# A change to a kernel

A Trainium2 kernel in raw Bass. Each change is traced through the code before it is run; then its result is given, and at the end why.

## The inputs

The reference program's inputs, by name, type and shape:

~~~text
x: float32 [16, 128, 256]
ctx_1024: float32 [16, 128, 256]
L0_xattn_w_q: float32 [256, 256]
L0_xattn_w_kv: float32 [256, 32]
L0_xattn_w_concat: float32 [256, 256]
L0_ffn_attn_nw: float32 [256]
L0_ffn_attn_nb: float32 [256]
L0_ffn_wg: float32 [256, 8]
L0_ffn_inter_w: float32 [8, 256, 1024]
L0_ffn_inter_b: float32 [8, 1024]
L0_ffn_output_w: float32 [8, 1024, 256]
L0_ffn_output_b: float32 [8, 256]
L0_ffn_res_inter_w: float32 [256, 1024]
L0_ffn_res_inter_b: float32 [1024]
L0_ffn_res_output_w: float32 [1024, 256]
L0_ffn_res_output_b: float32 [256]
L0_ffn_res_coef: float32 [256, 2]
~~~

## The kernel

This version passes the check below. Parts that the changes do not touch are left out, as marked.

~~~python
import concourse.bass as bass
from concourse import mybir
from contextlib import ExitStack
def xattn_moe_ffn_kernel(nc, x, ctx, w_q, w_kv, w_c, nw, nb, wg, inter_w, inter_b, output_w, output_b,
                         res_inter_w, res_inter_b, res_output_w, res_output_b, res_coef, out):
    f32 = mybir.dt.float32
    f32r = mybir.dt.float32r
    bf16 = mybir.dt.bfloat16
    f16 = mybir.dt.float16
    u32 = mybir.dt.uint32
    ALU = mybir.AluOpType
    ACT = mybir.ActivationFunctionType
    AX = mybir.AxisListType.X
    P = 128
    NBATCH, L, D = x.shape
    S = NBATCH * L
    DH = w_kv.shape[1] // 2
    NH = D // DH
    E, _, F = inter_w.shape
    KC = D // P
    FC = F // P
    T = 2
    UT = T * P
    U = S // UT
    CAP = -(-S // E)
    assert CAP == UT and L == P and KC == 2
    N = U + E
    REP = 6
    QPART = (0, 0, 0, 1, 1, 2)
    KPART = (0, 1, 2, 0, 1, 0)
    KS = REP * DH
    VW = 3 * DH + 1
    NG = E + 2
    SCALE = float(DH) ** -0.5
    ROW = D + 2
    R_RES, R_NW, R_NB = E * FC, E * FC + FC, E * FC + FC + KC
    NVEC = R_NB + KC
    x_v = x.rearrange("(u t) p d -> u p t d", t=T)
    ctx_v = ctx.rearrange("(u t) p d -> u p t d", t=T)
    out_v = out.rearrange("(b p) d -> b p d", p=P)
    dram_q = nc.dram_tensor("dram_q", [2, 3, D, UT], bf16).ap()
    disp = nc.dram_tensor("dispatched", [E * CAP + S, ROW], f32).ap()
    plan = [("small", 0), ("ln1", 0), ("wload", 0)]
    def front(u):
        return [("xn", u), ("tr", u), ("qkv", u), ("vt", u), ("stack", u)]
    def scores(u):
        return [("A", u, 0), ("A", u, 1), ("M", u)]
    def back(u):
        return [("B", u, 0), ("B", u, 1), ("PV", u, 0), ("PV", u, 1), ("oT", u), ("proj", u), ("ln2", u)]
    def gate(u):
        return [("cT", u), ("lg", u), ("lgT", u), ("loc", u)]
    def mlp(n):
        return [("up", n, c) for c in range(FC // 2)]
    def down(n):
        return [("down", n, t) for t in range(T)]
    def split(j):
        return [("wsplit", j)] + ([("wload", j + 1)] if j + 1 < 2 * E + 2 else [])
    def merge(main, extra):
        merged, done = [], 0
        for i, step in enumerate(main):
            merged.append(step)
            upto = (i + 1) * len(extra) // len(main)
            merged += extra[done:upto]
            done = upto
        return merged
    plan += front(0) + [("ln1", 1)] + scores(0) + front(1) + split(0) + split(1)
    for u in range(U):
        attention = back(u)
        if u + 1 < U:
            attention += scores(u + 1)
        attention += gate(u)
        if u + 2 < U:
            attention += front(u + 2)
        plan += merge(attention, (mlp(u - 1) if u >= 1 else []) + (down(u - 2) if u >= 2 else []))
    plan += split(2)
    for n in range(U - 1, N):
        if n >= U:
            plan += [("ein", n - U)]
        plan += merge(mlp(n), down(n - 1))
        if n - U + 1 < E:
            j = 2 * (n - U + 1) + 2
            plan += (split(j) if j > 2 else []) + split(j + 1)
    plan += down(N - 1)
    plan += [("end", 0)]
    with ExitStack() as ex:
        def sb(name, shape, dt, stack=ex):
            return stack.enter_context(nc.sbuf_tensor(name, shape, dt))
        ident = sb("ident", [P, P], f32)
        tri = sb("tri", [P, P], bf16)
        ones = sb("ones", [P, P], bf16)
        past = sb("past", [P, NBATCH], f32)
# ... lines 92 to 114 left out
        slot = sb("slot", [P, NBATCH], u32)
        core = sb("core", [P, 2, T, ROW], f32)
        t32 = sb("t32", [P, KC, UT], f32)
        xin_hi = sb("xin_hi", [P, 2, KC, UT], f32r)
        xin_lo = sb("xin_lo", [P, 2, KC, UT], f32r)
        h32 = sb("h32", [P, 2, 2, UT], f32)
        h_hi = sb("h_hi", [P, 2, FC, UT], f32r)
        h_lo = sb("h_lo", [P, 2, FC, UT], f32r)
        dtmp = sb("dtmp", [P, 2, D], f32)
        raw = sb("raw", [P, 2048], f32)
        w1r_hi = sb("w1r_hi", [P, KC, F], f32r)
        w1r_lo = sb("w1r_lo", [P, KC, F], f32r)
        w2r_hi = sb("w2r_hi", [P, FC, D], f32r)
        w2r_lo = sb("w2r_lo", [P, FC, D], f32r)
        wg_raw = sb("wg_raw", [P, KC, NG], f32)
        wg_hi = sb("wg_hi", [P, KC, NG], f32r)
        wg_lo = sb("wg_lo", [P, KC, NG], f32r)
        lgs = sb("lgs", [NG, UT], f32)
        gmax = sb("gmax", [P, T, 2], f32)
# ... lines 134 to 138 left out
        before = sb("before", [P, T, E], bf16)
# ... lines 140 to 151 left out
        xn = sb("xn", [P, T, D], f32, att)
# ... lines 153 to 176 left out
        p_hi = sb("p_hi", [P, 2, NH, P], f16, att)
        p_lo = sb("p_lo", [P, 2, NH, P], f16, att)
        p32 = sb("p32", [P, 2, 4, P], f32, att)
        o_sum = sb("o_sum", [P, NH, DH], f32, att)
        o_rec = sb("o_rec", [P, NH], f32, att)
        o_rows = sb("o_rows", [P, T, D], f32, att)
        oT_hi = sb("oT_hi", [P, KC, UT], f32r, att)
        oT_lo = sb("oT_lo", [P, KC, UT], f32r, att)
        att.close()
        w1e_hi = sb("w1e_hi", [P, KC, F], f32r)
        w1e_lo = sb("w1e_lo", [P, KC, F], f32r)
        w2e_hi = sb("w2e_hi", [P, FC, D], f32r)
        w2e_lo = sb("w2e_lo", [P, FC, D], f32r)
        drow = sb("drow", [P, 2, T, ROW], f32)
        rowid = sb("rowid", [P, 2, T], u32)
        accg = sb("accg", [P, 2, T, D], f32)
        yrow = sb("yrow", [P, 2, D], f32)
        W1 = [(w1r_hi, w1r_lo), (w1e_hi, w1e_lo)]
        W2 = [(w2r_hi, w2r_lo), (w2e_hi, w2e_lo)]
        def wset(n):
            return 0 if n < U else (n - U + 1) % 2
        bank = [ex.enter_context(nc.psum_tensor(f"bank{i}", [P, 512], f32)) for i in range(4)]
        pv = ex.enter_context(nc.psum_tensor("pv", [P, NH, 64], f32))
        ubank = [ex.enter_context(nc.psum_tensor(f"ubank{i}", [P, 2, UT], f32)) for i in range(2)]
        mbank, sbank = bank[0:2], bank[2:4]
        sems = {}
        def sem(name):
            if name not in sems:
                sems[name] = ex.enter_context(nc.semaphore(name))
            return sems[name]
        FREED = {
# ... lines 208 to 216 left out
        USES = {"small": ["vec"], "tr": ["ctxT", "xT"], "qkv": ["q", "kv"], "vt": ["v"], "M": ["M"], "oT": ["oT"],
# ... lines 218 to 229 left out
        def _(sp):
            def small(_):
                sp.dma_start(xs[:, 0:T, :], x_v[0]).then_inc(sem("x_in0"), 16)
                sp.dma_start(ctxs[:, :, :], ctx_v[0]).then_inc(sem("ctx_in"), 16)
# ... lines 234 to 251 left out
                for b in range(E // 2):
                    sp.dma_start(disp[b * 2 * CAP:(b + 1) * 2 * CAP, :].rearrange("(t p) d -> p t d", p=P),
                                 zrow[:, :, :]).then_inc(sem("disp_zero"), 16)
                sp.dma_start(out[S:S + 2 * CAP, :].rearrange("(t p) d -> p t d", p=P), zrow[:, :, 0:D])\
                  .then_inc(sem("acc_out"), 16)
            def ctx_load(u):
                sp.wait_ge(sem("ctxT_done"), u)
                sp.dma_start(ctxs[:, :, :], ctx_v[u]).then_inc(sem("ctx_in"), 16)
            def wload(j):
                if j >= 1:
                    sp.wait_ge(sem("w_lo"), j)
                e = j // 2 - 1
                src1 = res_inter_w if j < 2 else inter_w[e]
                src2 = res_output_w if j < 2 else output_w[e]
                if j % 2 == 0:
                    sp.dma_start(raw[:, :].rearrange("p (k f) -> p k f", k=KC),
                                 src1.rearrange("(k p) f -> p k f", p=P)).then_inc(sem("raw_in"), 16)
                else:
                    sp.dma_start(raw[:, :].rearrange("p (c d) -> p c d", c=FC),
                                 src2.rearrange("(c p) d -> p c d", p=P)).then_inc(sem("raw_in"), 16)
            def stack(u):
                r = u % 2
                sp.wait_ge(sem("q_parts"), u + 1)
                if u >= 2:
                    sp.wait_ge(sem(f"stack_in{r}"), 12 * 16 * (u // 2))
                sp.dma_start(dram_q[r].rearrange("a (m p) t -> p a m t", p=P), qpart[:, :, :, :])\
                  .then_inc(sem("q_spill"), 16)
                sp.wait_ge(sem("k_parts"), u + 1)
                if u >= 2:
                    sp.wait_ge(sem("b_done"), 8 * (u - 1))
                for i, part in enumerate(KPART):
                    sp.dma_start(kstack[i * DH:(i + 1) * DH, r, :], kpart[:, part, :])\
                      .then_inc(sem(f"stack_in{r}"), 16)
                sp.wait_ge(sem("q_spill"), 16 * (u + 1))
                for i, part in enumerate(QPART):
                    sp.dma_start(qstack[i * DH:(i + 1) * DH, r, :, :],
                                 dram_q[r, part].rearrange("(h d) t -> d h t", d=DH))\
                      .then_inc(sem(f"stack_in{r}"), 16)
            def maxima(u):
                sp.wait_ge(sem("m_split"), u + 1)
                for b in range(T):
                    for part in range(2):
                        sp.dma_start(qstack[KS + part:KS + part + 1, u % 2, :, b * P:(b + 1) * P],
                                     nmax[b * NH:(b + 1) * NH, part, :]).then_inc(sem(f"m_in{u % 2}"), 16)
            def expert_in(e):
                if e == 0:
                    for r in range(2):
                        sp.wait_ge(sem(f"disp_in{r}"), 16 * T * U // 2)
                if e >= 2:
                    sp.wait_ge(sem("down_read"), T * (U + e - 1))
                sp.dma_start(outb[:, e % 2, :], output_b[e].partition_broadcast(P)).then_inc(sem(f"outb_in{e % 2}"), 16)
                sp.dma_start(drow[:, e % 2, :, :], disp[e * CAP:(e + 1) * CAP, :].rearrange("(t p) d -> p t d", p=P))\
                  .then_inc(sem(f"drow_in{e % 2}"), 16)
            def down(n, t):
                if n < U:
                    sp.wait_ge(sem("acc_ready"), T * n + t + 1)
                    sp.dma_start(out_v[T * n + t], xs[:, T * n + t, :]).then_inc(sem("acc_out"), 16)
            def end(_):
                sp.wait_ge(sem("acc_out"), 16 * (NBATCH + 1))
# ... lines 311 to 329 left out
        def _(pool):
            steps = [0]
            def own(ins):
                steps[0] += 1
                ins.then_inc(sem("pool_step"), 1)
                pool.wait_ge(sem("pool_step"), steps[0])
            def small(_):
                own(pool.memset(ident[:, :], 0.0))
                pool.affine_select(out=ident[:, :], in_=ident[:, :], compare_op=ALU.not_equal, fill=1.0, base=0,
# ... lines 339 to 354 left out
                pool.memset(zrow[:, :, D + 1], 0.0).then_inc(sem("zrow_ready"), 1)
            def ln1(part):
                a, b = (0, T) if part == 0 else (T, NBATCH)
                pool.wait_ge(sem("mhalf_ready"), 1)
                pool.wait_ge(sem("ln1_var"), part + 1)
                pool.tensor_tensor(rs1[:, a:b], va1[:, a:b], mhalf[:, a:b], ALU.pow).then_inc(sem("ln1_rs"), 1)
            def ln2(u):
                c = slice(T * u, T * u + T)
                pool.wait_ge(sem("ln2_var"), u + 1)
                own(pool.tensor_tensor(y1[:, c], va2[:, c], mhalf[:, c], ALU.pow))
                own(pool.tensor_tensor(ysq[:, c], y1[:, c], y1[:, c], ALU.mult))
                own(pool.tensor_tensor(ysq[:, c], ysq[:, c], mv2[:, c, 1], ALU.mult))
                own(pool.tensor_scalar(vr2[:, c], ysq[:, c], 1e-12, None, ALU.add))
                own(pool.tensor_tensor(y2[:, c], vr2[:, c], mhalf[:, c], ALU.pow))
                pool.tensor_scalar(oneplus[:, c], y1[:, c], 1.0, None, ALU.add).then_inc(sem("ln2_done"), 1)
                pool.tensor_tensor(mrs[:, c], y1[:, c], mv2[:, c, 0], ALU.mult).then_inc(sem("ln2_done"), 1)
                pool.tensor_tensor(cscale[:, c], y1[:, c], y2[:, c], ALU.mult).then_inc(sem("ln2_done"), 1)
            def wsplit(j):
                w = wset(0 if j < 2 else U + j // 2 - 1)
                hi, lo = (W1 if j % 2 == 0 else W2)[w]
                hi = hi[:, :, :].rearrange("p a b -> p (a b)")
                lo = lo[:, :, :].rearrange("p a b -> p (a b)")
                for q in range(4):
                    c = slice(512 * q, 512 * q + 512)
                    pool.wait_ge(sem("w_hi"), 4 * j + q + 1)
                    ins = pool.tensor_tensor(lo[:, c], raw[:, c], hi[:, c].bitcast(f32), ALU.subtract)
                ins.then_inc(sem("w_lo"), 1)
            def scatter(u):
                pool.wait_ge(sem("slot_ready"), u + 1)
                if u == 0:
                    pool.wait_ge(sem("disp_zero"), 16 * (E // 2))
                for t in range(T):
                    i = T * u + t
                    pool.indirect_dma_start(out=disp[:, :], in_=core[:, u % 2, t, :], in_offset=None,
                                            out_offset=bass.IndirectOffsetOnAxis(ap=slot[:, i:i + 1], axis=0))\
                        .then_inc(sem(f"disp_in{u % 2}"), 16)
            def expert_in(e):
                pool.wait_ge(sem("rowid_ready"), e + 1)
                if e == 0:
                    pool.wait_ge(sem("acc_out"), 16 * (NBATCH + 1))
                if e >= 2:
                    pool.wait_ge(sem("y_ready"), T * (e - 1))
                    for t in range(T):
                        pool.wait_ge(sem(f"y_out{t}"), 16 * (e - 1))
                for t in range(T):
                    pool.indirect_dma_start(out=accg[:, e % 2, t, :], in_=out[:, :], out_offset=None,
                                            in_offset=bass.IndirectOffsetOnAxis(ap=rowid[:, e % 2, t:t + 1], axis=0))\
                        .then_inc(sem(f"accg_in{e % 2}"), 16)
            def down(n, t):
                e = n - U
                if e < 0:
                    return
                pool.wait_ge(sem("y_ready"), T * e + t + 1)
                pool.indirect_dma_start(out=out[:, :], in_=yrow[:, t, :], in_offset=None,
                                        out_offset=bass.IndirectOffsetOnAxis(ap=rowid[:, e % 2, t:t + 1], axis=0))\
                    .then_inc(sem(f"y_out{t}"), 16)
            def end(_):
                for t in range(T):
                    pool.wait_ge(sem(f"y_out{t}"), 16 * E)
            for step in plan:
                kind, k = step[0], step[1:]
                if kind == "small":
                    small(*k)
                elif kind == "ln1":
                    ln1(*k)
                elif kind == "ln2":
                    ln2(*k)
                elif kind == "wsplit":
                    wsplit(*k)
                elif kind == "loc":
                    scatter(*k)
                elif kind == "ein":
                    expert_in(*k)
                elif kind == "down":
                    down(*k)
                elif kind == "end":
                    end(*k)
        @block.tensor
        def _(pe):
            def claim(*key):
                held_before = before_it[key]
                if held_before is not None:
                    name, value = FREED[held_before[0]]
                    pe.wait_ge(sem(name), value(*held_before[1:]))
                return mbank[place[key]]
            def transposes(dst, src, done):
                for kc in range(KC):
                    for t in range(T):
                        o = kc * UT + t * P
                        last = nc.tensor.transpose(dst[:, o:o + P], src[:, t, kc * P:(kc + 1) * P], ident[:, :])
                last.then_inc(sem(done), 1)
            def product3(dst, w_hi, w_lo, v_hi, v_lo):
                n = len(w_hi)
                for kc in range(n):
                    nc.tensor.matmul(dst, w_hi[kc], v_hi[kc], start=(kc == 0), stop=False)
                    nc.tensor.matmul(dst, w_hi[kc], v_lo[kc], start=False, stop=False)
                    last = nc.tensor.matmul(dst, w_lo[kc], v_hi[kc], start=False, stop=(kc == n - 1))
                return last
            def chunks(a, cols=slice(None)):
                return [a[:, kc, cols] for kc in range(KC)]
            def small(_):
                pe.wait_ge(sem("ident_ready"), 1)
                pe.wait_ge(sem("vec_in"), 64)
                b = claim("vec", 0)
                nc.tensor.transpose(b[:, 0:NVEC], vrow[0:NVEC, :], ident[0:NVEC, 0:NVEC]).then_inc(sem("vec_done"), 1)
            def tr(u):
                pe.wait_ge(sem("ctx_in"), 16 * (u + 1))
                transposes(claim("ctxT", u), ctxs, "ctxT_done")
                pe.wait_ge(sem("xn_ready"), u + 1)
                transposes(claim("xT", u), xn, "xT_done")
            def qkv(u):
                if u == 0:
                    pe.wait_ge(sem("smallw_lo"), 4)
                b = claim("q", u)
                pe.wait_ge(sem("x_split"), u + 1)
                for m in range(KC):
                    c = slice(m * P, (m + 1) * P)
# ... lines 472 to 474 left out
                b = claim("kv", u)
                pe.wait_ge(sem("ctx_split"), u + 1)
                product3(b[0:64, 0:UT], chunks(wkv_hi), chunks(wkv_lo), chunks(cT_hi), chunks(cT_lo))\
                    .then_inc(sem("kv_done"), 1)
            def vt(u):
                b = claim("v", u)
                pe.wait_ge(sem("vT_ready"), u + 1)
                for t in range(T):
                    last = nc.tensor.transpose(b[:, 32 * t:32 * t + 32], vT[32:64, t * P:(t + 1) * P],
                                               ident[32:64, 32:64])
                last.then_inc(sem("v_done"), 1)
            def score_max(u, b):
                r = u % 2
                if b == 0:
                    pe.wait_ge(sem(f"stack_in{r}"), 12 * 16 * (u // 2 + 1))
                for g in range(4):
                    i = 8 * u + 4 * b + g
                    s_free(i, u, "A")
                    for h in range(4):
                        last = nc.tensor.matmul(s_bank(i, u, "A")[:, h * P:(h + 1) * P],
                                                qstack[0:KS, r, 4 * g + h, b * P:(b + 1) * P],
                                                kstack[0:KS, r, b * P:(b + 1) * P], start=True, stop=True)
                    last.then_inc(sem("a_done"), 1)
            def s_bank(i, u, kind):
                return sbank[i % 2]
            def s_free(i, u, kind):
                prev = s_prev[(kind, i)]
                if prev is not None:
                    pe.wait_ge(sem("a_read" if prev[0] == "A" else "b_exp"), prev[1] + 1)
            def max_rows(u):
                b = claim("M", u)
                pe.wait_ge(sem("a_read"), 8 * (u + 1))
                nc.tensor.transpose(b[0:T * NH, 0:P], smax[:, :], ident[:, :]).then_inc(sem("m_done"), 1)
            def scores_T(u, b):
                r = u % 2
                if b == 0:
                    pe.wait_ge(sem(f"m_in{r}"), 4 * 16 * (u // 2 + 1))
                for g in range(4):
                    i = 8 * u + 4 * b + g
                    s_free(i, u, "B")
                    nc.tensor.matmul(s_bank(i, u, "B")[:, :], kstack[:, r, b * P:(b + 1) * P],
                                     qstack[:, r, 4 * g:4 * g + 4, b * P:(b + 1) * P], start=True, stop=True)\
                        .then_inc(sem("b_done"), 1)
            def weigh(u, b):
                i = T * u + b
                pe.wait_ge(sem("v_parts"), u + 1)
                pe.wait_ge(sem("p_lo"), 4 * (i + 1))
                if i >= 1:
                    pe.wait_ge(sem("o_ready"), i)
                for h in range(NH):
                    nc.tensor.matmul(pv[:, h, 0:VW], p_hi[:, i % 2, h, :], vparts[:, u % 2, b, :],
                                     start=True, stop=False)
                    last = nc.tensor.matmul(pv[:, h, 0:VW], p_lo[:, i % 2, h, :], vparts[:, u % 2, b, :],
                                            start=False, stop=True)
                last.then_inc(sem("pv_done"), 1)
            def oT(u):
                b = claim("oT", u)
                pe.wait_ge(sem("o_ready"), T * (u + 1))
                transposes(b, o_rows, "oT_done")
            def proj(u):
                b = claim("proj", u)
                pe.wait_ge(sem("oT_split"), u + 1)
                for t in range(T):
                    c = slice(t * P, (t + 1) * P)
                    last = product3(b[:, t * D:(t + 1) * D], chunks(oT_hi, c), chunks(oT_lo, c),
                                    chunks(wc_hi), chunks(wc_lo))
                last.then_inc(sem("proj_done"), 1)
            def cT(u):
                b = claim("cT", u)
                pe.wait_ge(sem("core_ready"), u + 1)
                transposes(b, core[:, u % 2, :, 0:D], "cT_done")
            def lg(u):
                b = claim("lg", u)
                pe.wait_ge(sem("xin_lo"), u + 1)
                product3(b[0:NG, 0:UT], chunks(wg_hi), chunks(wg_lo), chunks(xin_hi[:, u % 2, :, :]),
                         chunks(xin_lo[:, u % 2, :, :])).then_inc(sem("lg_done"), 1)
            def lgT(u):
                b = claim("lgT", u)
                pe.wait_ge(sem("lg_copied"), u + 1)
                for t in range(T):
                    last = nc.tensor.transpose(b[:, t * NG:(t + 1) * NG], lgs[0:NG, t * P:(t + 1) * P],
                                               ident[0:NG, 0:NG])
                last.then_inc(sem("lgT_done"), 1)
            def loc(u):
                b = claim("loc", u)
                if u == 0:
                    pe.wait_ge(sem("route_const"), 6)
                pe.wait_ge(sem("onehot_ready"), u + 1)
                for t in range(T):
                    o = b[:, t * E:(t + 1) * E]
                    nc.tensor.matmul(o, tri[:, :], onehot[:, t, :], start=True, stop=False)
                    last = nc.tensor.matmul(o, ones[:, :], before[:, t, :], start=False, stop=True)
                last.then_inc(sem("loc_done"), 1)
            def ein(e):
                b = claim("cT", U + e)
                pe.wait_ge(sem(f"drow_in{e % 2}"), 16 * (e // 2 + 1))
                transposes(b, drow[:, e % 2, :, 0:D], "cT_done")
            def up(n, c2):
                i = (FC // 2) * n + c2
                w_hi, w_lo = W1[wset(n)]
                if c2 == 0:
                    pe.wait_ge(sem("xin_lo"), n + 1)
                    pe.wait_ge(sem("w_lo"), 1 if n < U else 2 * (n - U) + 3)
                if i >= 2:
                    pe.wait_ge(sem("gelu_done"), 2 * (i - 1))
                v_hi, v_lo = chunks(xin_hi[:, n % 2, :, :]), chunks(xin_lo[:, n % 2, :, :])
                for j in range(2):
                    c = slice((2 * c2 + j) * P, (2 * c2 + j + 1) * P)
                    last = product3(ubank[i % 2][:, j, :], chunks(w_hi, c), chunks(w_lo, c), v_hi, v_lo)
                last.then_inc(sem("up_done"), 1)
            def down(n, t):
                b = claim("down", n, t)
                w_hi, w_lo = W2[wset(n)]
                if t == 0:
                    pe.wait_ge(sem("h_lo"), (FC // 2) * (n + 1))
                    pe.wait_ge(sem("w_lo"), 2 if n < U else 2 * (n - U) + 4)
                c = slice(t * P, (t + 1) * P)
                product3(b[:, 0:D], [h_hi[:, n % 2, f, c] for f in range(FC)],
                         [h_lo[:, n % 2, f, c] for f in range(FC)],
                         [w_hi[:, f, :] for f in range(FC)], [w_lo[:, f, :] for f in range(FC)])\
                    .then_inc(sem("down_done"), 1)
            s_prev, s_order = {}, []
            for step in plan:
                if step[0] in ("A", "B"):
                    for g in range(4):
# ... lines 600 to 609 left out
        def _(act):
            def copy(dst, src, scale=1.0):
                return nc.scalar.activation(dst, src, ACT.Copy, scale=scale)
            def small(_):
                act.wait_ge(sem("small_in"), 16 * 6)
                act.wait_ge(sem("wkv_zero"), 1)
                for hi, rw in ((wq_hi, wq_raw), (wkv_hi, wkv_raw), (wc_hi, wc_raw), (wg_hi, wg_raw)):
                    copy(hi[:, :, :], rw[:, :, :]).then_inc(sem("smallw_hi"), 1)
            def tr(u):
                act.wait_ge(sem("ctxT_done"), u + 1)
                if u >= 1:
                    act.wait_ge(sem("kv_done"), u)
                copy(cT_hi[:, :, :], mbank[place[("ctxT", u)]][:, :].rearrange("p (k t) -> p k t", k=KC))\
                    .then_inc(sem("ctx_hi"), 1)
                act.wait_ge(sem("xT_done"), u + 1)
                copy(xT_hi[:, :, :], mbank[place[("xT", u)]][:, :].rearrange("p (k t) -> p k t", k=KC))\
                    .then_inc(sem("x_hi"), 1)
            def qkv(u):
                act.wait_ge(sem("q_done"), u + 1)
                if u >= 1:
# ... lines 630 to 636 left out
                b = mbank[place[("kv", u)]]
                copy(kpart[:, 0, :], b[0:DH, 0:UT]).then_inc(sem("k_hi"), 1)
                copy(vT[32:64, :], b[32:64, 0:UT]).then_inc(sem("vT_ready"), 1)
            def max_rows(u):
                act.wait_ge(sem("m_done"), u + 1)
                if u >= 1:
                    act.wait_ge(sem(f"m_in{(u - 1) % 2}"), 4 * 16 * ((u - 1) // 2 + 1))
                copy(nmax[:, 0, :], mbank[place[("M", u)]][0:T * NH, 0:P], -1.0).then_inc(sem("m_hi"), 1)
            def scores_T(u, b):
                i = T * u + b
# ... lines 647 to 657 left out
            def oT(u):
                act.wait_ge(sem("oT_done"), u + 1)
                if u >= 1:
                    act.wait_ge(sem("proj_done"), u)
                copy(oT_hi[:, :, :], mbank[place[("oT", u)]][:, :].rearrange("p (k t) -> p k t", k=KC))\
                    .then_inc(sem("oT_hi"), 1)
            def xin(n):
                act.wait_ge(sem("ao_t"), n + 1)
                if n >= 2:
                    act.wait_ge(sem("up_done"), (FC // 2) * (n - 1))
                    if n - 2 < U:
                        act.wait_ge(sem("lg_done"), n - 1)
                copy(xin_hi[:, n % 2, :, :], t32[:, :, :]).then_inc(sem("xin_hi"), 1)
            def lg(u):
                act.wait_ge(sem("lg_done"), u + 1)
                if u >= 1:
                    act.wait_ge(sem("lgT_done"), u)
                copy(lgs[:, :], mbank[place[("lg", u)]][0:NG, 0:UT]).then_inc(sem("lg_copied"), 1)
            def lgT(u):
                act.wait_ge(sem("gate_read"), u + 1)
                nc.scalar.activation(ge[:, :, :], gd[:, :, :], ACT.Exp).then_inc(sem("gate_exp"), 1)
            def wsplit(j):
                w = wset(0 if j < 2 else U + j // 2 - 1)
                hi = (W1 if j % 2 == 0 else W2)[w][0][:, :, :].rearrange("p a b -> p (a b)")
                act.wait_ge(sem("raw_in"), 16 * (j + 1))
                e = j // 2 - 1
                if e >= 0 and e % 2 == 0 and e < 2:
                    act.wait_ge(sem("lg_done"), U)
                    act.wait_ge(sem("x1_ready"), U)
                if e >= 0:
                    user = U - 1 if e == 1 else U + e - 2
                    if e >= 1:
                        act.wait_ge(sem("up_done"), (FC // 2) * (user + 1))
                        if j % 2 == 1:
                            act.wait_ge(sem("down_done"), T * (user + 1))
                for q in range(4):
                    copy(hi[:, 512 * q:512 * q + 512], raw[:, 512 * q:512 * q + 512]).then_inc(sem("w_hi"), 1)
            def up(n, c2):
                i = (FC // 2) * n + c2
                act.wait_ge(sem("up_done"), i + 1)
                if i >= 2:
                    act.wait_ge(sem("h_lo"), i - 1)
                if i == 0:
                    act.wait_ge(sem("vec_ready"), 1)
                for j in range(2):
                    col = (R_RES if n < U else (n - U) * FC) + 2 * c2 + j
                    nc.scalar.activation(h32[:, i % 2, j, :], ubank[i % 2][:, j, :], ACT.Gelu_apprx_tanh,
                                         bias=vecT[:, col:col + 1]).then_inc(sem("gelu_done"), 1)
                if n >= 2 and c2 == 0:
                    act.wait_ge(sem("down_done"), T * (n - 1))
                act.wait_ge(sem("gelu_done"), 2 * (i + 1))
                copy(h_hi[:, n % 2, 2 * c2:2 * c2 + 2, :], h32[:, i % 2, :, :]).then_inc(sem("h_hi"), 1)
            calls = {"small": small, "tr": tr, "qkv": qkv, "M": max_rows, "B": scores_T, "oT": oT, "cT": xin,
                     "ein": lambda e: xin(U + e), "lg": lg, "lgT": lgT, "wsplit": wsplit, "up": up}
# ... lines 712 to 715 left out
        def _(dve):
            V = nc.vector
            steps = [0]
            def own(ins):
                steps[0] += 1
                ins.then_inc(sem("dve_step"), 1)
                return steps[0]
            def after(n):
                dve.wait_ge(sem("dve_step"), n)
            def two(bank_):
                return bank_[:, :].rearrange("p (k t) -> p k t", k=KC)
            def small(_):
                V.memset(wkv_raw[:, :, DH:32], 0.0)
                V.memset(wkv_raw[:, :, 32 + DH:64], 0.0).then_inc(sem("wkv_zero"), 1)
                V.memset(vparts[:, :, :, 3 * DH:VW], 1.0).then_inc(sem("ones_ready"), 1)
                V.memset(kstack[KS:KS + 2, :, :], 1.0).then_inc(sem("ones_ready"), 1)
                dve.wait_ge(sem("vec_done"), 1)
                V.tensor_copy(vecT[:, :], mbank[place[("vec", 0)]][:, 0:NVEC]).then_inc(sem("vec_ready"), 1)
                for i, (hi, lo, rw) in enumerate(((wq_hi, wq_lo, wq_raw), (wkv_hi, wkv_lo, wkv_raw),
                                                  (wc_hi, wc_lo, wc_raw), (wg_hi, wg_lo, wg_raw))):
                    dve.wait_ge(sem("smallw_hi"), i + 1)
                    V.tensor_tensor(lo[:, :, :], rw[:, :, :], hi[:, :, :].bitcast(f32), ALU.subtract)\
                        .then_inc(sem("smallw_lo"), 1)
            def ln1(part):
                a, b = (0, T) if part == 0 else (T, NBATCH)
                if part == 0:
# ... lines 742 to 750 left out
                V.tensor_scalar(va1[:, a:b], mv1[:, a:b, 1], 1e-5, None, ALU.add).then_inc(sem("ln1_var"), 1)
            def norm_x(u):
                dve.wait_ge(sem("ln1_rs"), 1 if u == 0 else 2)
                if u >= 1:
                    dve.wait_ge(sem("xT_done"), u)
                for t in range(T):
                    i = T * u + t
                    ins = V.tensor_scalar(xn[:, t, :], xs[:, i, :], mv1[:, i, 0:1], rs1[:, i:i + 1],
                                          ALU.subtract, ALU.mult)
                ins.then_inc(sem("xn_ready"), 1)
            def tr(u):
                dve.wait_ge(sem("ctx_hi"), u + 1)
                V.tensor_tensor(cT_lo[:, :, :], two(mbank[place[("ctxT", u)]]), cT_hi[:, :, :].bitcast(f32),
                                ALU.subtract).then_inc(sem("ctx_split"), 1)
                dve.wait_ge(sem("x_hi"), u + 1)
                V.tensor_tensor(xT_lo[:, :, :], two(mbank[place[("xT", u)]]), xT_hi[:, :, :].bitcast(f32),
                                ALU.subtract).then_inc(sem("x_split"), 1)
            def qkv(u):
                dve.wait_ge(sem("q_hi"), u + 1)
                V.tensor_tensor(qres[:, :, :], two(mbank[place[("q", u)]]), qpart[:, 0, :, :], ALU.subtract)\
# ... lines 771 to 783 left out
            def vt(u):
                dve.wait_ge(sem("v_done"), u + 1)
                if u >= 2:
                    dve.wait_ge(sem("pv_done"), T * (u - 1))
                s = mbank[place[("v", u)]][:, 0:32 * T].rearrange("p (t d) -> p t d", t=T)[:, :, 0:DH]
                v = vparts[:, u % 2, :, :]
                after(own(V.tensor_copy(v[:, :, 0:DH], s)))
                V.tensor_tensor(vres[:, :, :], s, v[:, :, 0:DH], ALU.subtract).then_inc(sem("v_resid"), 1)
                dve.wait_ge(sem("v_resid"), u + 1)
                after(own(V.tensor_copy(v[:, :, DH:2 * DH], vres[:, :, :])))
                V.tensor_tensor(v[:, :, 2 * DH:3 * DH], vres[:, :, :], v[:, :, DH:2 * DH], ALU.subtract)\
                    .then_inc(sem("v_parts"), 1)
            def score_max(u, b):
                if u >= 1 and b == 0:
                    dve.wait_ge(sem("m_done"), u)
                for g in range(4):
                    i = 8 * u + 4 * b + g
                    dve.wait_ge(sem("a_done"), i + 1)
                    c = b * NH + 4 * g
                    V.reduce_max(smax[:, c:c + 4], sbank[i % 2][:, :].rearrange("p (h t) -> p h t", h=4), AX)\
                        .then_inc(sem("a_read"), 1)
            def max_rows(u):
                dve.wait_ge(sem("m_hi"), u + 1)
                V.scalar_tensor_tensor(out=nmax[:, 1, :], in0=mbank[place[("M", u)]][0:T * NH, 0:P], scalar=-1.0,
                                       in1=nmax[:, 0, :], op0=ALU.mult, op1=ALU.subtract).then_inc(sem("m_split"), 1)
            def scores_T(u, b):
                i = T * u + b
                for g in range(4):
                    k = 4 * i + g
                    dve.wait_ge(sem("b_exp"), k + 1)
                    V.tensor_tensor(p_lo[:, i % 2, 4 * g:4 * g + 4, :], p32[:, k % 2, :, :],
                                    p_hi[:, i % 2, 4 * g:4 * g + 4, :], ALU.subtract).then_inc(sem("p_lo"), 1)
            def weigh(u, b):
                i = T * u + b
                dve.wait_ge(sem("pv_done"), i + 1)
                if u >= 1 and b == 0:
                    dve.wait_ge(sem("oT_done"), u)
                V.reciprocal(o_rec[:, :], pv[:, :, VW - 1])
                n = own(V.tensor_reduce(o_sum[:, :, :], pv[:, :, 0:3 * DH].rearrange("p h (a d) -> p h d a", a=3),
                                        AX, ALU.add))
                after(n)
                V.tensor_tensor(o_rows[:, b, :].rearrange("p (h d) -> p h d", d=DH), o_sum[:, :, :],
                                o_rec[:, :].unsqueeze(2).broadcast_to([P, NH, DH]), ALU.mult)\
                    .then_inc(sem("o_ready"), 1)
            def oT(u):
                dve.wait_ge(sem("oT_hi"), u + 1)
                V.tensor_tensor(oT_lo[:, :, :], two(mbank[place[("oT", u)]]), oT_hi[:, :, :].bitcast(f32),
                                ALU.subtract).then_inc(sem("oT_split"), 1)
            def proj(u):
                c = slice(T * u, T * u + T)
                dve.wait_ge(sem("proj_done"), u + 1)
                V.tensor_tensor(xs[:, c, :], xs[:, c, :], mbank[place[("proj", u)]][:, :]
                                .rearrange("p (t d) -> p t d", t=T), ALU.add).then_inc(sem("x1_ready"), 1)
            def ln2(u):
                c = slice(T * u, T * u + T)
                dve.wait_ge(sem("x1_ready"), u + 1)
                for i in range(T * u, T * u + T):
                    n = own(V.bn_stats(stats[:, i, :], xs[:, i, :]))
                after(n)
                for i in range(T * u, T * u + T):
                    n = own(V.bn_aggr(mv2[:, i, :], stats[:, i, :]))
                after(n)
                V.tensor_scalar(va2[:, c], mv2[:, c, 1], 1e-5, None, ALU.add).then_inc(sem("ln2_var"), 1)
# ... lines 847 to 860 left out
            def xin(n):
                if n < U:
                    apply_ln2(n)
                dve.wait_ge(sem("cT_done"), n + 1)
                if n == 0:
                    dve.wait_ge(sem("vec_ready"), 1)
                if n >= U:
                    e = n - U
                    dve.wait_ge(sem(f"drow_in{e % 2}"), 16 * (e // 2 + 1))
                    if e >= 2:
                        dve.wait_ge(sem("y_out0"), 16 * (e - 1))
                        dve.wait_ge(sem("y_out1"), 16 * (e - 1))
                    V.tensor_copy(rowid[:, e % 2, :], drow[:, e % 2, :, D]).then_inc(sem("rowid_ready"), 1)
                for kc in range(KC):
                    ins = V.tensor_scalar(t32[:, kc, :], mbank[place[("cT", n)]][:, kc * UT:(kc + 1) * UT],
                                          vecT[:, R_NW + kc:R_NW + kc + 1], vecT[:, R_NB + kc:R_NB + kc + 1],
                                          ALU.mult, ALU.add)
                ins.then_inc(sem("ao_t"), 1)
                dve.wait_ge(sem("xin_hi"), n + 1)
                V.tensor_tensor(xin_lo[:, n % 2, :, :], t32[:, :, :], xin_hi[:, n % 2, :, :].bitcast(f32),
                                ALU.subtract).then_inc(sem("xin_lo"), 1)
            def gate(u):
                if u == 0:
# ... lines 884 to 889 left out
                V.tensor_tensor(gd[:, :, E:NG], L3[:, :, E:NG], gmax[:, :, 1:2].broadcast_to([P, T, 2]),
                                ALU.subtract).then_inc(sem("gate_read"), 1)
                dve.wait_ge(sem("gate_read"), u + 1)
                after(own(V.scalar_tensor_tensor(out=gkey[:, :, :], in0=gd[:, :, 0:E], scalar=0.0, in1=desc[:, :, :],
# ... lines 894 to 910 left out
            def place_rows(u):
# ... lines 912 to 923 left out
                V.tensor_tensor(core[:, u % 2, :, D + 1], gw[:, :], gkeep[:, :], ALU.mult)\
                    .then_inc(sem("slot_ready"), 1)
            def down(n, t):
                dve.wait_ge(sem("down_done"), T * n + t + 1)
                b = mbank[place[("down", n, t)]][:, 0:D]
                if n < U:
                    i = T * n + t
                    if i == 0:
                        dve.wait_ge(sem("resb_in"), 16)
                        after(steps[0])
                    V.tensor_tensor(dtmp[:, t, :], b, resb[:, :], ALU.add).then_inc(sem("down_read"), 1)
                    dve.wait_ge(sem("down_read"), T * n + t + 1)
                    V.scalar_tensor_tensor(out=xs[:, i, :], in0=dtmp[:, t, :], scalar=coef0[:, i:i + 1],
                                           in1=xs[:, i, :], op0=ALU.mult, op1=ALU.add).then_inc(sem("acc_ready"), 1)
                else:
                    e = n - U
                    if t == 0:
                        dve.wait_ge(sem(f"outb_in{e % 2}"), 16 * (e // 2 + 1))
                        dve.wait_ge(sem(f"accg_in{e % 2}"), 16 * T * (e // 2 + 1))
                    V.tensor_tensor(dtmp[:, t, :], b, outb[:, e % 2, :], ALU.add).then_inc(sem("down_read"), 1)
                    dve.wait_ge(sem("down_read"), T * n + t + 1)
                    if e >= 1:
                        dve.wait_ge(sem(f"y_out{t}"), 16 * e)
                    V.scalar_tensor_tensor(out=yrow[:, t, :], in0=dtmp[:, t, :],
                                           scalar=drow[:, e % 2, t, D + 1:ROW], in1=accg[:, e % 2, t, :],
                                           op0=ALU.mult, op1=ALU.add).then_inc(sem("y_ready"), 1)
            def up(n, c2):
                i = (FC // 2) * n + c2
                dve.wait_ge(sem("h_hi"), i + 1)
                V.tensor_tensor(h_lo[:, n % 2, 2 * c2:2 * c2 + 2, :], h32[:, i % 2, :, :],
                                h_hi[:, n % 2, 2 * c2:2 * c2 + 2, :].bitcast(f32), ALU.subtract)\
                    .then_inc(sem("h_lo"), 1)
            calls = {"small": small, "up": up, "ln1": ln1, "xn": norm_x, "tr": tr, "qkv": qkv, "vt": vt, "A": score_max,
                     "M": max_rows, "B": scores_T, "PV": weigh, "oT": oT, "proj": proj, "ln2": ln2, "cT": xin,
                     "ein": lambda e: xin(U + e), "lgT": gate, "loc": place_rows, "down": down}
            for step in plan:
                if step[0] in calls:
                    calls[step[0]](*step[1:])
_INS = ['x', 'ctx_1024', 'L0_xattn_w_q', 'L0_xattn_w_kv', 'L0_xattn_w_concat', 'L0_ffn_attn_nw', 'L0_ffn_attn_nb',
        'L0_ffn_wg', 'L0_ffn_inter_w', 'L0_ffn_inter_b', 'L0_ffn_output_w', 'L0_ffn_output_b', 'L0_ffn_res_inter_w',
        'L0_ffn_res_inter_b', 'L0_ffn_res_output_w', 'L0_ffn_res_output_b', 'L0_ffn_res_coef']
def kernel(**inputs):
# ... lines 966 to 971 left out
    for name in _INS:
        a = _np.ascontiguousarray(inputs[name])
        arrays[f"in_{name}"] = a
        args.append(nc.dram_tensor(f"in_{name}", a.shape, _mybir.dt.from_np(a.dtype), kind="ExternalInput").ap())
    nb, l, d = inputs['x'].shape
    args.append(nc.dram_tensor("out_rows", (nb * l + 512, d), _mybir.dt.float32, kind="ExternalOutput").ap())
# ... lines 978 to 981 left out
~~~

## The check

Each version is built for the chip and then run in the instruction-level simulator with its race detector on. The run must end, and the outputs must be finite and agree with the reference within bounds. A version can fail by a data race, a semaphore race, a deadlock, NaN or inf, wrong values, a read of memory that it has not written, or a refusal by the build. The simulator fills memory that was never written with NaN and refuses most reads of bytes that still belong to an earlier tile.

## Change 1, to the kernel above

~~~diff
--- before.py
+++ after.py
@@ -40,7 +40,7 @@
     out_v = out.rearrange("(b p) d -> b p d", p=P)
     dram_q = nc.dram_tensor("dram_q", [2, 3, D, UT], bf16).ap()
     disp = nc.dram_tensor("dispatched", [E * CAP + S, ROW], f32).ap()
-    plan = [("small", 0), ("ln1", 0), ("wload", 0)]
+    plan = [("small", 0), ("ln1", 0), ("wload", 0), ("wload", 1)]
     def front(u):
         return [("xn", u), ("tr", u), ("qkv", u), ("vt", u), ("stack", u)]
     def scores(u):
@@ -54,7 +54,7 @@
     def down(n):
         return [("down", n, t) for t in range(T)]
     def split(j):
-        return [("wsplit", j)] + ([("wload", j + 1)] if j + 1 < 2 * E + 2 else [])
+        return [("wsplit", j)] + ([("wload", j + 2)] if j + 2 < 2 * E + 2 else [])
     def merge(main, extra):
         merged, done = [], 0
         for i, step in enumerate(main):
@@ -72,14 +72,19 @@
         if u + 2 < U:
             attention += front(u + 2)
         plan += merge(attention, (mlp(u - 1) if u >= 1 else []) + (down(u - 2) if u >= 2 else []))
-    plan += split(2)
-    for n in range(U - 1, N):
-        if n >= U:
-            plan += [("ein", n - U)]
-        plan += merge(mlp(n), down(n - 1))
-        if n - U + 1 < E:
-            j = 2 * (n - U + 1) + 2
-            plan += (split(j) if j > 2 else []) + split(j + 1)
+    plan += merge(mlp(U - 1), split(2) + split(3) + down(U - 2))
+    plan += [("ein", 0)] + split(4) + split(5)
+    for e in range(E):
+        nxt = [("ein", e + 1), ("gather", e + 1)] if e + 1 < E else []
+        j = 2 * (e + 2) + 2
+        new = (split(j), split(j + 1)) if e + 2 < E else ([], [])
+        up, low = mlp(U + e), down(U + e - 1)
+        if e == 0:
+            plan += low[:1] + up[:2] + low[1:] + [("gather", 0)] + up[2:] + nxt
+        else:
+            plan += up[:1] + new[0] + low[:1] + up[1:2] + low[1:] + new[1] + up[2:3] + nxt + up[3:]
+        if e == 0:
+            plan += new[0] + new[1]
     plan += down(N - 1)
     plan += [("end", 0)]
     with ExitStack() as ex:
@@ -121,7 +126,7 @@
         h_hi = sb("h_hi", [P, 2, FC, UT], f32r)
         h_lo = sb("h_lo", [P, 2, FC, UT], f32r)
         dtmp = sb("dtmp", [P, 2, D], f32)
-        raw = sb("raw", [P, 2048], f32)
+        raw = sb("raw", [P, 2, 2048], f32)
         w1r_hi = sb("w1r_hi", [P, KC, F], f32r)
         w1r_lo = sb("w1r_lo", [P, KC, F], f32r)
         w2r_hi = sb("w2r_hi", [P, FC, D], f32r)
@@ -183,18 +188,16 @@
         oT_hi = sb("oT_hi", [P, KC, UT], f32r, att)
         oT_lo = sb("oT_lo", [P, KC, UT], f32r, att)
         att.close()
-        w1e_hi = sb("w1e_hi", [P, KC, F], f32r)
-        w1e_lo = sb("w1e_lo", [P, KC, F], f32r)
-        w2e_hi = sb("w2e_hi", [P, FC, D], f32r)
-        w2e_lo = sb("w2e_lo", [P, FC, D], f32r)
+        W1 = [(w1r_hi, w1r_lo)] + [(sb(f"w1e{i}_hi", [P, KC, F], f32r), sb(f"w1e{i}_lo", [P, KC, F], f32r))
+                                   for i in range(2)]
+        W2 = [(w2r_hi, w2r_lo)] + [(sb(f"w2e{i}_hi", [P, FC, D], f32r), sb(f"w2e{i}_lo", [P, FC, D], f32r))
+                                   for i in range(2)]
         drow = sb("drow", [P, 2, T, ROW], f32)
         rowid = sb("rowid", [P, 2, T], u32)
         accg = sb("accg", [P, 2, T, D], f32)
         yrow = sb("yrow", [P, 2, D], f32)
-        W1 = [(w1r_hi, w1r_lo), (w1e_hi, w1e_lo)]
-        W2 = [(w2r_hi, w2r_lo), (w2e_hi, w2e_lo)]
         def wset(n):
-            return 0 if n < U else (n - U + 1) % 2
+            return 0 if n < U else (n - U + 1) % 3
         bank = [ex.enter_context(nc.psum_tensor(f"bank{i}", [P, 512], f32)) for i in range(4)]
         pv = ex.enter_context(nc.psum_tensor("pv", [P, NH, 64], f32))
         ubank = [ex.enter_context(nc.psum_tensor(f"ubank{i}", [P, 2, UT], f32)) for i in range(2)]
@@ -258,17 +261,18 @@
                 sp.wait_ge(sem("ctxT_done"), u)
                 sp.dma_start(ctxs[:, :, :], ctx_v[u]).then_inc(sem("ctx_in"), 16)
             def wload(j):
-                if j >= 1:
-                    sp.wait_ge(sem("w_lo"), j)
+                if j >= 2:
+                    sp.wait_ge(sem("w_lo"), 2 * (j - 1))
+                    sp.wait_ge(sem("w_lo2"), 2 * (j - 1))
                 e = j // 2 - 1
                 src1 = res_inter_w if j < 2 else inter_w[e]
                 src2 = res_output_w if j < 2 else output_w[e]
                 if j % 2 == 0:
-                    sp.dma_start(raw[:, :].rearrange("p (k f) -> p k f", k=KC),
-                                 src1.rearrange("(k p) f -> p k f", p=P)).then_inc(sem("raw_in"), 16)
+                    sp.dma_start(raw[:, j % 2, :].rearrange("p (k f) -> p k f", k=KC),
+                                 src1.rearrange("(k p) f -> p k f", p=P)).then_inc(sem(f"raw_in{j % 2}"), 16)
                 else:
-                    sp.dma_start(raw[:, :].rearrange("p (c d) -> p c d", c=FC),
-                                 src2.rearrange("(c p) d -> p c d", p=P)).then_inc(sem("raw_in"), 16)
+                    sp.dma_start(raw[:, j % 2, :].rearrange("p (c d) -> p c d", c=FC),
+                                 src2.rearrange("(c p) d -> p c d", p=P)).then_inc(sem(f"raw_in{j % 2}"), 16)
             def stack(u):
                 r = u % 2
                 sp.wait_ge(sem("q_parts"), u + 1)
@@ -374,11 +378,11 @@
                 hi, lo = (W1 if j % 2 == 0 else W2)[w]
                 hi = hi[:, :, :].rearrange("p a b -> p (a b)")
                 lo = lo[:, :, :].rearrange("p a b -> p (a b)")
-                for q in range(4):
+                for q in range(0, 4, 2):
                     c = slice(512 * q, 512 * q + 512)
                     pool.wait_ge(sem("w_hi"), 4 * j + q + 1)
-                    ins = pool.tensor_tensor(lo[:, c], raw[:, c], hi[:, c].bitcast(f32), ALU.subtract)
-                ins.then_inc(sem("w_lo"), 1)
+                    pool.tensor_tensor(lo[:, c], raw[:, j % 2, c], hi[:, c].bitcast(f32), ALU.subtract)\
+                        .then_inc(sem("w_lo"), 1)
             def scatter(u):
                 pool.wait_ge(sem("slot_ready"), u + 1)
                 if u == 0:
@@ -388,7 +392,7 @@
                     pool.indirect_dma_start(out=disp[:, :], in_=core[:, u % 2, t, :], in_offset=None,
                                             out_offset=bass.IndirectOffsetOnAxis(ap=slot[:, i:i + 1], axis=0))\
                         .then_inc(sem(f"disp_in{u % 2}"), 16)
-            def expert_in(e):
+            def gather(e):
                 pool.wait_ge(sem("rowid_ready"), e + 1)
                 if e == 0:
                     pool.wait_ge(sem("acc_out"), 16 * (NBATCH + 1))
@@ -423,8 +427,8 @@
                     wsplit(*k)
                 elif kind == "loc":
                     scatter(*k)
-                elif kind == "ein":
-                    expert_in(*k)
+                elif kind == "gather":
+                    gather(*k)
                 elif kind == "down":
                     down(*k)
                 elif kind == "end":
@@ -569,12 +573,15 @@
                 b = claim("cT", U + e)
                 pe.wait_ge(sem(f"drow_in{e % 2}"), 16 * (e // 2 + 1))
                 transposes(b, drow[:, e % 2, :, 0:D], "cT_done")
+            def weights_in(j):
+                pe.wait_ge(sem("w_lo"), 2 * (j + 1))
+                pe.wait_ge(sem("w_lo2"), 2 * (j + 1))
             def up(n, c2):
                 i = (FC // 2) * n + c2
                 w_hi, w_lo = W1[wset(n)]
                 if c2 == 0:
                     pe.wait_ge(sem("xin_lo"), n + 1)
-                    pe.wait_ge(sem("w_lo"), 1 if n < U else 2 * (n - U) + 3)
+                    weights_in(0 if n < U else 2 * (n - U) + 2)
                 if i >= 2:
                     pe.wait_ge(sem("gelu_done"), 2 * (i - 1))
                 v_hi, v_lo = chunks(xin_hi[:, n % 2, :, :]), chunks(xin_lo[:, n % 2, :, :])
@@ -587,7 +594,7 @@
                 w_hi, w_lo = W2[wset(n)]
                 if t == 0:
                     pe.wait_ge(sem("h_lo"), (FC // 2) * (n + 1))
-                    pe.wait_ge(sem("w_lo"), 2 if n < U else 2 * (n - U) + 4)
+                    weights_in(1 if n < U else 2 * (n - U) + 3)
                 c = slice(t * P, (t + 1) * P)
                 product3(b[:, 0:D], [h_hi[:, n % 2, f, c] for f in range(FC)],
                          [h_lo[:, n % 2, f, c] for f in range(FC)],
@@ -679,19 +686,17 @@
             def wsplit(j):
                 w = wset(0 if j < 2 else U + j // 2 - 1)
                 hi = (W1 if j % 2 == 0 else W2)[w][0][:, :, :].rearrange("p a b -> p (a b)")
-                act.wait_ge(sem("raw_in"), 16 * (j + 1))
+                act.wait_ge(sem(f"raw_in{j % 2}"), 16 * (j // 2 + 1))
                 e = j // 2 - 1
-                if e >= 0 and e % 2 == 0 and e < 2:
-                    act.wait_ge(sem("lg_done"), U)
+                if 0 <= e < 2:
                     act.wait_ge(sem("x1_ready"), U)
-                if e >= 0:
-                    user = U - 1 if e == 1 else U + e - 2
-                    if e >= 1:
-                        act.wait_ge(sem("up_done"), (FC // 2) * (user + 1))
-                        if j % 2 == 1:
-                            act.wait_ge(sem("down_done"), T * (user + 1))
+                if e >= 2:
+                    user = U - 1 if e == 2 else U + e - 3
+                    act.wait_ge(sem("up_done"), (FC // 2) * (user + 1))
+                    if j % 2 == 1:
+                        act.wait_ge(sem("down_done"), T * (user + 1))
                 for q in range(4):
-                    copy(hi[:, 512 * q:512 * q + 512], raw[:, 512 * q:512 * q + 512]).then_inc(sem("w_hi"), 1)
+                    copy(hi[:, 512 * q:512 * q + 512], raw[:, j % 2, 512 * q:512 * q + 512]).then_inc(sem("w_hi"), 1)
             def up(n, c2):
                 i = (FC // 2) * n + c2
                 act.wait_ge(sem("up_done"), i + 1)
@@ -953,7 +958,17 @@
                 V.tensor_tensor(h_lo[:, n % 2, 2 * c2:2 * c2 + 2, :], h32[:, i % 2, :, :],
                                 h_hi[:, n % 2, 2 * c2:2 * c2 + 2, :].bitcast(f32), ALU.subtract)\
                     .then_inc(sem("h_lo"), 1)
-            calls = {"small": small, "up": up, "ln1": ln1, "xn": norm_x, "tr": tr, "qkv": qkv, "vt": vt, "A": score_max,
+            def wsplit(j):
+                w = wset(0 if j < 2 else U + j // 2 - 1)
+                hi, lo = (W1 if j % 2 == 0 else W2)[w]
+                hi = hi[:, :, :].rearrange("p a b -> p (a b)")
+                lo = lo[:, :, :].rearrange("p a b -> p (a b)")
+                for q in range(1, 4, 2):
+                    c = slice(512 * q, 512 * q + 512)
+                    dve.wait_ge(sem("w_hi"), 4 * j + q + 1)
+                    V.tensor_tensor(lo[:, c], raw[:, j % 2, c], hi[:, c].bitcast(f32), ALU.subtract)\
+                        .then_inc(sem("w_lo2"), 1)
+            calls = {"small": small, "wsplit": wsplit, "up": up, "ln1": ln1, "xn": norm_x, "tr": tr, "qkv": qkv, "vt": vt, "A": score_max,
                      "M": max_rows, "B": scores_T, "PV": weigh, "oT": oT, "proj": proj, "ln2": ln2, "cT": xin,
                      "ein": lambda e: xin(U + e), "lgT": gate, "loc": place_rows, "down": down}
             for step in plan:
~~~

### Trace

**Step 1. The hunks.**
1. `plan` starts with `wload 0` and `wload 1`.
2. `split(j)` emits `wload j+2`.
3. The tail is rewritten: `ein` is separate from `gather`, and `wsplit` steps are placed inside the experts' MLP steps.
4. `raw` grows to `[P, 2, 2048]`, 8 KiB more per partition.
5. `W1`, `W2` have three sets, two over the closed `att` area (32 KiB more); `wset` is modulo 3.
6. SP `wload` waits on `w_lo` and `w_lo2`, and signals `raw_in0/1`.
7. Pool `wsplit` takes quarters 0 and 2; `expert_in` is renamed `gather`.
8. PE `weights_in` replaces the `w_lo` waits.
9. ACT `wsplit` has new user waits and loses `lg_done`.
10. DVE gains `wsplit` for quarters 1 and 3.

**Step 2. Constants.** `CAP == UT` gives S = 256E, so U = E. `raw` is KC·F = 2048, so F = 1024 and FC = 8; T = 2. E = 4 is used for hand runs and generality is checked after.

**Step 3. Is a `raw` slot overwritten early?** `wload(2)` waits for `w_lo` 2 and `w_lo2` 2. `wsplit(0)` gives two on Pool and two on DVE. The DVE's last quarter waits for `w_hi` 4j+4, so all four ACT copies are done as well. `wload(7)` waits for 12 and 12, which is `wsplit` 0 to 5. The last, `wload(9)`, waits for 16, that is through `wsplit(7)`. Each parity semaphore has one load in flight, and ACT waits for 16·(j//2+1). Closed by `sp.wait_ge(sem("w_lo"), 2 * (j - 1))` and `sp.wait_ge(sem("w_lo2"), 2 * (j - 1))` together.

**Step 4. Weight sets.** Experts 0, 1, 2, 3 take sets 1, 2, 0, 1. For expert 2, `user` = U-1: `up_done` 4U and `down_done` 2U, both from steps before `wsplit(6)`. For expert 3, `user` = U: `up(U,3)` is before `wsplit(8)`, and `down(U,1)` is before `wsplit(9)`. Pool and DVE write `lo` only after `w_hi`, thus after ACT's waits. PE readers: `weights_in(2*(n-U)+2)` waits for 2(j+1) on both counters, which is exact. No hazard and no cycle here.

**Step 5. Does dropping `lg_done` expose the `att` area?** The merge gives `up(U-1,0)`, `wsplit(2)`, `up(U-1,1)`, and so on. ACT has already passed `up_done` for `up(U-1,0)`, which PE issues after `lg(U-1)`, and matmuls complete in program order as the Trainium skill's TensorE page states. `x1_ready` U covers the projection's reads of `oT_hi` and `oT_lo`, and the earlier attention chain. Parts of the `att` list are left out, so the rest of it cannot be checked.

**Step 6. Space.** Growth is 8 KiB plus 32 KiB less any overlap with `att`. The printed base tiles are about 102 KiB, and the tail is 64 KiB of weights plus about 10 KiB. Several allocations are left out, so no total can be formed; what is printed leaves a margin of about 30 KiB under 208 KiB.

**Step 7. Tail schedule, E = 4.**
- After `ein 0`: `wsplit4, wload6, wsplit5, wload7`.
- e=0: `down(U-1,0)`, `up(U,0)`, `up(U,1)`, `down(U-1,1)`, `gather 0`, `up(U,2)`, `up(U,3)`, `ein 1`, `gather 1`, `wsplit6, wload8, wsplit7, wload9`.
- e=1: `up(U+1,0)`, `wsplit8`, `down(U,0)`, `up`, `down(U,1)`, `wsplit9`, `up`, `ein 2`, `gather 2`, `up`.
- e=2: `up`, `down(U+1,0)`, `up`, `down(U+1,1)`, `up`, `ein 3`, `gather 3`, `up`.

ACT `up(U,0)` wants `down_done` 2(U-1), from `down(U-2)`, which is earlier. `gather 0` wants `acc_out` after `down(U-1,1)`, also earlier. `xin(U+1)` wants `up_done` 4U, earlier. DVE `xin(U+2)` wants `y_out` 16, from Pool's `down(U,t)`, earlier. The printed waits show no cycle. The bank placement and `FREED` are left out.

**Step 8. `accg` and `rowid`.** `gather(2)` waits for `y_ready` 2 and `y_out` 16 before reusing `accg[0]`. DVE waits for both `y_out` before rewriting `rowid[0]`. Both close on their own lines.

**Step 9. Does `ein 2` overwrite `drow[:, 0]` while it is read?** SP does `sp.wait_ge(sem("down_read"), T * (U + e - 1))`; with e = 2 this is 2(U+1). That value is reached by the first DVE instruction of `down(U,1)`: `V.tensor_tensor(dtmp...).then_inc(sem("down_read"), 1)`, count T·U+1+1. After it, DVE issues `scalar_tensor_tensor` with `scalar=drow[:, e % 2, t, D + 1:ROW]`, that is `drow[:, 0, 1, 257]`, signalled by `y_ready`. SP never waits for `y_ready` in its printed lines, and the DMA then writes all of `drow[:, 0, :, :]`. `down_read` alone does not order the two.

**Step 10. What ordered them before?** In the old plan `down(U,1)` preceded `split(6)`, `split(7)` and then `ein 2`. Pool's `down(U,1)` waited for `y_ready` 2 and only then ran `wsplit(6)`, giving `w_lo` 7; SP's `wload(7)` waited for `w_lo` 7 before reaching `ein 2`. So the scalar read was ordered through Pool. For `ein 3`, `wload(9)` with `w_lo` 9 did the same.

**Step 11. Does the new plan keep that path?** With E = 4, SP's last `wload` is 9, whose waits (16 on each counter) need only `wsplit(7)`, which is before `down(U,0)`. `split(8)` and `split(9)` emit no load, because 10 < 10 is false. Between `wload9` and `ein 2` SP has no step with a wait; its `down` acts only for n < U. The outb DMA adds none. So the last multiply-add of `down(U,1)` and the `drow` DMA are unordered. `ein 3` repeats this against `drow[:, 1, 1, 257]`, where the multiply-add even waits for `y_out1` after `down_read`.

**Step 12. Other E.** For larger E a middle trip is covered: `wload(11)` waits for `wsplit(9)`, which Pool and DVE run after `down(U,1)`. The last two `ein` steps never have such a load, as `j + 2 < 2 * E + 2` fails for j = 2E, 2E+1, and `ein(E-1)` has no split at all. The hole exists for every E of at least 3.

**Step 13. Weighing.** The `raw` rotation, weight sets and counters close. The unordered `drow` overwrite against DVE's scalar read is missing an edge on every schedule. Actual timing may leave values intact, but the race detector looks for order. The forecast is a data race on `drow`, at the first `ein` that no later `wload` protects.

Verdict before the run: it fails with a data race (chance of passing: 10 in 100).

### Result

The version failed with a data race.

~~~text
RaceCondition: Single-core race (core 0)
WRITE(drow) without proper synchronization with prior op READ(drow) which is DVE instruction #823, but this WRITE is only synchronized with DVE instructions through #822. The current op is SDMA packets on HWDGE queue of SP (qSPDynamicHW) engines 0,1,2,3,4,5,6,7,8,9,10,11,12,13,14,15 (#215 on engine 0).
Prior Instruction I-6827 : DVE TensorScalarPtr wait:S[y_out1]>=64 out=[dt.float32@yrow_set+256:[[512, 128], [1, 256]]] in=[dt.float32@dtmp_set+256:[[512, 128], [1, 256]], dt.float32@drow_set+515:[[1032, 128], [1, 1]], dt.float32@accg_set+256:[[1024, 128], [1, 256]]] op0=AluOpType.mult reverse0=False op1=AluOpType.add reverse1=False apply_transpose=False is_tensor_scalar_addr=False is_scalar_tensor_tensor=True is_tensor_tensor_scan=False negate_second_output=False  update:S[y_ready]++1
Current Instruction I-374 :  SP DMACopy out=[dt.float32@drow_set:[[1032, 128], [258, 2], [1, 258]]] in=[dt.float32@dispatched_set+396288:[[258, 128], [33024, 2], [1, 258]]] queue=qSPDynamicHW mode=Copy oob_is_err=True cce_op=AluOpType.bypass single_packet=False ant_dge_precooked=True  update:S[drow_in0]+=16
~~~

## Trying a fix

Steps 9 and 12 found this. Offset 515 is `drow[:, 0, 1, 257]`, `y_out1` 64 marks expert 4, source row 396288/258 = 1536 marks `ein 6`; `down_read` ends at #822. SP must instead wait for #823's `y_ready`, which also follows both `outb` adds.

~~~diff
--- before.py
+++ after.py
@@ -303,5 +303,5 @@
                         sp.wait_ge(sem(f"disp_in{r}"), 16 * T * U // 2)
                 if e >= 2:
-                    sp.wait_ge(sem("down_read"), T * (U + e - 1))
+                    sp.wait_ge(sem("y_ready"), T * (e - 1))
                 sp.dma_start(outb[:, e % 2, :], output_b[e].partition_broadcast(P)).then_inc(sem(f"outb_in{e % 2}"), 16)
                 sp.dma_start(drow[:, e % 2, :, :], disp[e * CAP:(e + 1) * CAP, :].rearrange("(t p) d -> p t d", p=P))\
~~~

For `ein 6` the count is 10, reached only by expert 4's second multiply-add. DVE itself waits for `down_read` before it, so the `outb` slot stays covered. Every `down(U+e-2)` precedes `ein e` in the plan, so no cycle is added, and one engine raises `y_ready` in order. No space changes. What remains is a fault after `ein 6`, in the last gathers or weight splits, or a wrong value; both look unlikely. Chance of passing: 93 in 100.

The patched version passed the check.

The run confirms the direct edge: the race is gone and no later fault shows; the patched version was not run on a chip. It cures the fault. The `outb` load now waits for the multiply-add too, which it does not need; a `y_ready` wait between the two DMAs would keep `down_read` for `outb`. "`down_read` ends at #822" holds only for the value that SP awaited; the semaphore itself counts on.

## Why change 1 failed

The rule that decides is that a DMA may overwrite `drow` only after its last reader has signalled. `down_read` signals the bias add, and the multiply-add that still reads `drow` signals only `y_ready`. Before the change, Pool's wait before `wsplit(14)` and then `wload(15)` carried that edge to SP.

A chip could be harmed (not run): nothing orders the DMA after the reader, so expert 6's weight could scale expert 4's row.

The trace in hindsight. Step 9 decided it, by separating the `down_read` increment from the later scalar read; steps 10 and 11 showed the indirect order and its loss. The hand runs took E = 4 as an assumption. Step 12's general argument covers the reported load: with E = 8, `ein 5` is protected by `wload(17)`, which needs 32 on both counters, while before `ein 6` no load waits for any split later than `wsplit(15)`, and Pool and DVE both run that one before `down(U+4,1)`. Steps 5, 6 and 7 left doubts on the `att` list, the space total and bank placement, all resting on left-out lines. The pass of the patched version settles them for the simulator and the build, not for the chip. The trace named no second fault, and the run showed none.

To carry over. When a prefetch is made deeper or steps are reordered, check each buffer overwrite whose own wait counts an earlier instruction than the last reader, and run the final trips, where the loads whose waits gave the order by accident are no longer emitted.
